# A change to a kernel

A Trainium2 kernel in Tile. Each change is traced through the code before it is run; then its result is given, and at the end why.

## The inputs

The reference program's inputs, by name, type and shape:

~~~text
L0_attn_u: float32 [2, 1024, 1024]
L0_attn_Lambda_ri: float32 [64, 2]
L0_attn_p_ri: float32 [64, 2]
L0_attn_q_ri: float32 [64, 2]
L0_attn_Vc_ri: float32 [64, 64, 2]
L0_attn_Ct_ri: float32 [1, 64, 2]
L0_attn_Bp: float32 [64, 1]
L0_attn_D: float32 [1]
L0_attn_log_step: float32 [1]
L0_ffn_gate_qweight: int32 [128, 2752]
L0_ffn_gate_scales: float32 [8, 2752]
L0_ffn_gate_qzeros: int32 [8, 344]
L0_ffn_gate_g_idx: int32 [1024]
L0_ffn_up_qweight: int32 [128, 2752]
L0_ffn_up_scales: float32 [8, 2752]
L0_ffn_up_qzeros: int32 [8, 344]
L0_ffn_up_g_idx: int32 [1024]
L0_ffn_down_qweight: int32 [344, 1024]
L0_ffn_down_scales: float32 [21, 1024]
L0_ffn_down_qzeros: int32 [21, 128]
L0_ffn_down_g_idx: int32 [2752]
~~~

## The kernel

This version passes the check below. Parts that the changes do not touch are left out, as marked.

~~~python
import math
from contextlib import ExitStack
import concourse.bass as bass
import concourse.tile as tile
from concourse import mybir
from concourse.masks import make_identity
from concourse._compat import with_exitstack
F32 = mybir.dt.float32
BF16 = mybir.dt.bfloat16
I32 = mybir.dt.int32
U8 = mybir.dt.uint8
F32R = mybir.dt.float32r
AF = mybir.ActivationFunctionType
ALU = mybir.AluOpType
AX = mybir.AxisListType
PSUM = bass.MemoryType.PSUM
DRAM = bass.MemoryType.DRAM
P = 128
HID = 1024
INTER = 2752
TOK = 2048
TB = 512
NT = TB // P
NC = HID // P
NF = (INTER + P - 1) // P
GK = 8
GD = 21
TW = 6
WIDE = INTER // P
HALF = INTER - WIDE * P
WAVES = [list(range(3 * w, 3 * w + 3)) for w in range(5)] + [[15, 16], [17, 18], [19, 20]]
STEPS = [(w, g) for w in range(len(WAVES)) for g in range(GK)]
NH = HID // 512
NST = 64
EPS = 1e-5
# ... lines 36 to 38 left out
ROUND = 12582912.0
def width(f):
    return min(P, INTER - f * P)
@with_exitstack
def macaron_s4_kernel(
# ... lines 44 to 57 left out
    gate_idx,
    up_qw,
    up_s,
    up_qz,
    up_idx,
    down_qw,
    down_s,
    down_qz,
    down_idx,
    c_rows,
    c_half,
    c_dft,
    c_eight,
    c_shift,
    c_row,
    out,
):
    nc = tc.nc
    u = u.flatten_outer_dims()
    out = out.flatten_outer_dims()
    const = ctx.enter_context(tc.tile_pool(name="const", bufs=1))
    small = ctx.enter_context(tc.tile_pool(name="small", bufs=2))
    xpool = ctx.enter_context(tc.tile_pool(name="x", bufs=10))
    xtpool = ctx.enter_context(tc.tile_pool(name="xT", bufs=2))
    hpool = ctx.enter_context(tc.tile_pool(name="h", bufs=2 * NF))
    wpool = ctx.enter_context(tc.tile_pool(name="w", bufs=6))
    gpool = ctx.enter_context(tc.tile_pool(name="g", bufs=2))
    ypool = ctx.enter_context(tc.tile_pool(name="y", bufs=4))
    apool = ctx.enter_context(tc.tile_pool(name="acc", bufs=6, space=PSUM))
    ppool = ctx.enter_context(tc.tile_pool(name="ps", bufs=2, space=PSUM))
    dpool = ctx.enter_context(tc.tile_pool(name="dram", bufs=1, space=DRAM))
    def bank(name):
        return ppool.tile([P, 512], F32, tag="ps", name=name)
    def acc(name):
        return apool.tile([P, 512], F32, tag="acc", name=name)
    def t4(name):
        return xpool.tile([P, HID], F32, tag="x", name=name)
    def t2(name, dt=F32):
        return hpool.tile([P, 512], dt, tag="h", name=name)
    ident = const.tile([P, P], F32, tag="ident", name="ident")
    make_identity(nc, ident)
    row_t = const.tile([P, 1], F32, tag="row", name="row_t")
    shift_t = const.tile([P, 1], I32, tag="shift", name="shift_t")
    x = {}
    ln = {}
    def load_x(b, src):
        x[b] = []
        for t in range(NT):
            xt = t4(f"x_{b}_{t}")
            nc.sync.dma_start(xt, src[t])
            x[b].append(xt)
    def rows_of(dram, b):
        return [dram[bass.ds(b * TB + t * P, P), :] for t in range(NT)]
    def moments(b, k, then=None):
        name = f"{b}_{k}"
        stats = small.tile([P, NT, 2, 6], F32, tag="stats", name=f"stats_{name}")
        mv = small.tile([P, NT, 2], F32, tag="mv", name=f"mv_{name}")
        for t in range(NT):
            for i in range(2):
                nc.vector.bn_stats(stats[:, t, i, :], x[b][t][:, bass.ts(i, 512)])
            nc.vector.bn_aggr(mv[:, t, :], stats[:, t, :, :].rearrange("p a s -> p (a s)"))
            if then:
                then(t, mv[:, t, 0:1])
        ve = small.tile([P, NT], F32, tag="ve", name=f"ve_{name}")
        nc.vector.tensor_scalar(ve, mv[:, :, 1], EPS, None, ALU.add)
        r = small.tile([P, NT], F32, tag="r", name=f"r_{name}")
        half = small.tile([P, NT], I32, tag="half", name=f"half_{name}")
        nc.vector.tensor_scalar(half, ve.bitcast(I32), 1, None, ALU.logical_shift_right)
        nc.vector.tensor_scalar(
            r.bitcast(I32), half, -1.0, float(0x5F3759DF), ALU.mult, ALU.add
        )
        ln[b] = (mv, ve, r)
    def deviations(b, k, sign=1.0):
        mv, ve, r = ln.pop(b)
        e = small.tile([P, NT], F32, tag="e", name=f"e_{b}_{k}")
        for three in (3.0, 12.0, 768.0):
            nc.vector.tensor_tensor(e, r, r, ALU.mult)
            nc.vector.tensor_tensor(e, e, ve, ALU.mult)
            nc.vector.scalar_tensor_tensor(r, e, three, r, ALU.subtract, ALU.mult)
        nc.vector.tensor_scalar(r, r, -sign / 8192, None, ALU.mult)
        for t in range(NT):
            ln[b, t] = (mv[:, t, 0:1], r[:, t : t + 1], k)
    def normalized(b, t):
        m, r, k = ln[b, t]
        n = t4(f"xn_{b}_{k}_{t}")
        nc.vector.tensor_scalar(n, x[b][t], m, r, ALU.subtract, ALU.mult)
        return n
    def turned(n, half, name, bank=bank):
        ps = bank(name)
        for k in range(4):
            nc.tensor.transpose(ps[:, bass.ts(k, P)], n[:, bass.ts(4 * half + k, P)], ident)
        return ps.rearrange("p (c t) -> p c t", c=4)
    pieces = {}
    def turn(b, t, n, half, bank=bank):
        k = ln[b, t][2]
        if b not in pieces:
            pieces[b] = [
                xtpool.tile([P, NC, TB], F32R, tag="xT", name=f"xT{w}_{b}_{k}") for w in ("h", "l")
            ]
        hi, lo = (a[:, 4 * half : 4 * half + 4, bass.ts(t, P)] for a in pieces[b])
        ps = turned(n, half, f"pt_{b}_{k}_{t}_{half}", bank)
        nc.scalar.copy(hi, ps)
        nc.vector.tensor_tensor(lo, ps, hi.bitcast(F32), ALU.subtract)
    def warm():
        ps = bank("warm")
        for _ in range(32):
            nc.tensor.transpose(ps[:, :P], ident, ident)
    UNITS = 2 * WIDE + 1
    rat = const.tile([P, UNITS, GK], F32, tag="rat", name="rat")
    ratd = const.tile([P, NC, GD], F32, tag="ratd", name="ratd")
    s_gu = const.tile([P, UNITS, GK], F32, tag="s_gu", name="s_gu")
    s_dn = const.tile([P, NC, GD], F32, tag="s_dn", name="s_dn")
    z_dram = dpool.tile([2 * GK, INTER], BF16, tag="z", name="z_dram")
    zd_dram = dpool.tile([GD, HID], BF16, tag="zd", name="zd_dram")
    ok = const.tile([P, 8], F32, tag="ok", name="ok")
    flag = const.tile([1, 1], I32, tag="flag", name="flag")
    SEG = 8
    SEGD = 4
    def zero_points():
        n, nd = INTER // 8 // SEG, HID // 8 // SEGD
        z = t2("zq").bitcast(I32)[:, : n + nd]
        nc.gpsimd.memset(z, 0)
        for i, src in enumerate((gate_qz, up_qz)):
            own = slice(GK * SEG * i, GK * SEG * (i + 1))
            nc.scalar.dma_start(z[own, :n], src.rearrange("g (s n) -> (g s) n", s=SEG))
        nc.scalar.dma_start(z[: GD * SEGD, n:], down_qz.rearrange("g (s n) -> (g s) n", s=SEGD))
        zi = t4("zi").bitcast(I32)[:, : 8 * (n + nd)]
        for k in range(8):
            nc.vector.tensor_scalar(
                zi.rearrange("p (a k) -> p k a", k=8)[:, k, :],
                z,
                4 * k,
                15,
                ALU.logical_shift_right,
                ALU.bitwise_and,
            )
        tab = t2("ztab").bitcast(BF16)[:, : 8 * (n + nd)]
        nc.vector.tensor_scalar(tab, zi, 1.0, None, ALU.add)
        nc.scalar.dma_start(z_dram.rearrange("g (s n) -> (g s) n", s=SEG), tab[:, : 8 * n])
        nc.scalar.dma_start(
            zd_dram.rearrange("g (s n) -> (g s) n", s=SEGD), tab[: GD * SEGD, 8 * n :]
        )
    def inverse(inv, s, name):
        sq = t2(f"sq_{name}")[:, : s.shape[1]]
        nc.vector.tensor_tensor(sq, s, s, ALU.mult)
        nc.vector.scalar_tensor_tensor(inv, sq, 2.0**-60, s, ALU.is_lt, ALU.add)
        nc.vector.reciprocal(inv, inv)
    def scales(k0, k1, queue=nc.sync):
        n = k1 - k0
        row = t4(f"srow_{k0}")
        for m, src in enumerate((gate_s, up_s)):
            queue.dma_start(row[m * GK : (m + 1) * GK, : n * P], src[:, k0 * P : k1 * P])
        ps = bank(f"ps_s{k0}")
        u0, u1 = 2 * k0, 2 * k1
        for k in range(n):
            nc.tensor.transpose(
                ps[:, bass.ts(k, 2 * GK)], row[: 2 * GK, bass.ts(k, P)], ident[: 2 * GK, : 2 * GK]
            )
        if k1 == WIDE:
            row = t2("srow_half")
            for m, src in enumerate((gate_s, up_s)):
                queue.dma_start(row[:GK, m * HALF : (m + 1) * HALF], src[:, WIDE * P :])
            nc.tensor.transpose(ps[:, bass.ts(2 * n, GK)], row[:GK, :P], ident[:GK, :GK])
            u1 = UNITS
        s = s_gu[:, u0:u1]
        flat = lambda a: a.rearrange("p u g -> p (u g)")
        nc.vector.tensor_copy(flat(s), ps[:, : (u1 - u0) * GK])
        inv = t2(f"inv_{k0}")[:, : (u1 - u0) * GK]
        inverse(inv, flat(s), k0)
        own = rat[:, u0:u1]
        inv = inv.rearrange("p (u g) -> p u g", g=GK)
        nc.vector.tensor_tensor(own[:, :, : GK - 1], s[:, :, : GK - 1], inv[:, :, 1:], ALU.mult)
        nc.vector.tensor_copy(own[:, :, GK - 1 :], s[:, :, GK - 1 :])
    def scales_down():
        ps = bank("ps_d")
        for i in range(2):
            row = t2(f"drow_{i}")
            nc.sync.dma_start(row[:GD], down_s[:, bass.ts(i, 512)])
            for k in range(4):
                nc.tensor.transpose(
                    ps[:, bass.ts(4 * i + k, GD)], row[:GD, bass.ts(k, P)], ident[:GD, :GD]
                )
        n = NC * GD
        flat = s_dn.rearrange("p c g -> p (c g)")
        nc.vector.tensor_copy(flat, ps[:, :n])
        inv = t2("inv_d")[:, :n]
        inverse(inv, flat, "d")
        inv = inv.rearrange("p (c g) -> p c g", c=NC)
# ... lines 246 to 249 left out
    def in_range(s, col):
        n = s.shape[1]
        sq = t2(f"rs_{col}")[:, :n]
        nc.vector.tensor_tensor(sq, s, s, ALU.mult)
        for k, (op, lim) in enumerate(((ALU.is_ge, 2.0**-60), (ALU.is_le, 2.0**60))):
            t = t2(f"rg_{col}_{k}")[:, :n]
            nc.vector.tensor_scalar(t, sq, lim, None, op)
            nc.vector.tensor_reduce(ok[:, col + k : col + k + 1], t, AX.X, ALU.min)
    def in_order():
        nc.gpsimd.memset(ok, 1.0)
        in_range(s_gu.rearrange("p u g -> p (u g)"), 0)
        in_range(s_dn.rearrange("p c g -> p (c g)"), 2)
        ix = t4("ix")
        for dst, src, o in ((row_t, c_row, HID - 2), (shift_t.bitcast(F32), c_shift.bitcast(F32), HID - 1)):
            nc.sync.dma_start(ix[:, o : o + 1], src)
# ... lines 265 to 271 left out
        nc.sync.dma_start(raw[full : full + 1, 2, : INTER - full * P], down_idx[full * P :].unsqueeze(0))
        f = t4("ixf")[:32, : 3 * P].rearrange("p (i k) -> p i k", i=3)
        nc.vector.tensor_copy(f, raw)
        nc.vector.tensor_scalar(f, f, float(GD - 1), None, ALU.min)
        want = small.tile([32, 1], F32, tag="want", name="want")
# ... lines 277 to 282 left out
        all_ok = small.tile([P, 1], F32, tag="all_ok", name="all_ok")
        nc.vector.tensor_reduce(all_ok, ok[:, 0:6], AX.X, ALU.min)
        ps = bank("ps_ok")
        nc.tensor.matmul(ps[:1, :1], all_ok, ok[:, 6:7], start=True, stop=True)
        nc.vector.tensor_scalar(flag, ps[:1, :1], P - 0.5, None, ALU.is_lt)
    def units(w):
        got = [2 * f + i for i in range(2) for f in WAVES[w]]
        return got + [2 * WIDE] * (w == len(WAVES) - 1)
    width_of = lambda w: len(units(w)) * P
    w_q = [
        dpool.tile([HID, width_of(w)], F32, tag=f"wq{w}", name=f"wq{w}") for w in range(len(WAVES))
    ]
    wd_q = [dpool.tile([INTER, 512], F32, tag=f"wdq{a}", name=f"wdq{a}") for a in range(NH)]
    def columns(w):
        f0, f1 = WAVES[w][0], WAVES[w][-1] + 1
        got = [(i, f0 * P, f1 * P) for i in range(2)]
        if w == len(WAVES) - 1:
            got += [(i, WIDE * P, INTER) for i in range(2)]
        o = 0
        for i, lo, hi in got:
            yield slice(o, o + hi - lo), i, lo, hi
            o += hi - lo
    packed = {}
    NIBBLES = 0x0F0F0F0F
    def fetch(w):
        raw = t4(f"raw_{w}").bitcast(I32)[:, : width_of(w)]
        for own, i, lo, hi in columns(w):
            nc.sync.dma_start(raw[:, own], (gate_qw, up_qw)[i][:, lo:hi])
        packed[w] = [raw, None]
    def fetch_zeros(w):
        z = t4(f"z_{w}").bitcast(BF16)[:, : width_of(w)]
        for own, i, lo, hi in columns(w):
            src = z_dram[GK * i : GK * i + GK, lo:hi]
            nc.sync.dma_start(z[:, own], src.unsqueeze(1).to_broadcast([GK, 16, hi - lo]))
        packed[w][1] = z
    def bytes_of(raw, even):
        nc.vector.tensor_scalar(even, raw, NIBBLES, None, ALU.bitwise_and)
        nc.vector.tensor_scalar(raw, raw, 4, NIBBLES, ALU.logical_shift_right, ALU.bitwise_and)
        view = lambda a: a.bitcast(U8).rearrange("p (n k) -> p k n", k=4)
        return view(even), view(raw)
    def split(w):
        raw = packed[w][0]
        even = t4(f"even_{w}").bitcast(I32)[:, : width_of(w)]
        packed[w][0] = bytes_of(raw, even)
    def dequantize(w, j):
        parts, z = packed[w]
        q = wpool.tile([P, width_of(w)], F32R, tag="w", name=f"q_{w}_{j}")
        src = parts[j % 2][:, j // 2, :]
        nc.vector.tensor_tensor(q, src, z, ALU.subtract)
        dst = w_q[w].rearrange("(r j) n -> j r n", j=8)[j]
        nc.sync.dma_start(dst, q.bitcast(F32))
        if j == 7:
            packed.pop(w)
    def fetch_down(a, rt):
        n = min(P, INTER // 8 - rt * P)
        cs = bass.ts(a, 512)
        both = t4(f"rawd_{a}_{rt}").bitcast(I32)[:n].rearrange("p (i n) -> p i n", i=2)
        nc.sync.dma_start(both[:, 0], down_qw[rt * P : rt * P + n, cs])
        z = t4(f"zd_{a}_{rt}").bitcast(BF16)[:n, :512]
        g0 = 8 * rt
        full = min(8, GD - g0)
        src = zd_dram[g0 : g0 + full, cs]
        nc.sync.dma_start(z[: 16 * full], src.unsqueeze(1).to_broadcast([full, 16, 512]))
        if n > 16 * full:
            rest = n - 16 * full
            nc.sync.dma_start(z[16 * full :], zd_dram[GD - 1 : GD, cs].to_broadcast([rest, 512]))
        packed[a, rt] = (both, z)
    def split_down(a, rt):
        both, z = packed[a, rt]
        packed[a, rt] = (bytes_of(both[:, 0], both[:, 1]), z)
    def dequantize_down(a, rt, j):
        parts, z = packed[a, rt]
        n = z.shape[0]
        q = wpool.tile([P, 512], F32R, tag="w", name=f"qd_{a}_{rt}_{j}")[:n]
        nc.vector.tensor_tensor(q, parts[j % 2][:, j // 2, :], z, ALU.subtract)
        rows = wd_q[a][8 * P * rt : 8 * P * rt + 8 * n]
        nc.sync.dma_start(rows.rearrange("(r j) n -> j r n", j=8)[j], q.bitcast(F32))
        if j == 7:
            packed.pop((a, rt))
    def first_weights(up, dn, at):
        for w in range(1, len(WAVES)):
            s0 = 8 * w - 12
            at(up, max(0, s0 - 3), lambda w=w: (fetch(w), fetch_zeros(w)))
            at(up, max(0, s0 - 1), lambda w=w: split(w))
            for j in range(8):
                s = s0 + j if w > 1 else j // 2
                at(up, s, lambda w=w, j=j: dequantize(w, j))
        s0 = len(STEPS) - 12
        when = lambda n: (up, s0 + n) if n < 12 else (dn, (5 * (n - 12)) // 6)
        for n in range(6 * 8):
            k, j = divmod(n, 8)
            a, rt = divmod(k, 3)
            if j == 0:
                at(*when(max(0, n - 3)), lambda a=a, rt=rt: fetch_down(a, rt))
                at(*when(max(0, n - 1)), lambda a=a, rt=rt: split_down(a, rt))
            at(*when(n), lambda a=a, rt=rt, j=j: dequantize_down(a, rt, j))
    AHEAD = 3
    def load_w(j, s):
        w, g = STEPS[s]
        t = wpool.tile([P, width_of(w)], F32R, tag="w", name=f"w_{j}_{s}")
        nc.sync.dma_start(t.bitcast(F32), w_q[w][bass.ts(g, P), :])
        return t
    def load_down(j, a, f):
        t = wpool.tile([P, 512], F32R, tag="w", name=f"wd_{j}_{a}_{f}")
        m = width(f)
        for o in range(0, P, m):
            nc.sync.dma_start(t[o : o + m].bitcast(F32), wd_q[a][f * P : f * P + m, :])
        return t
    h = {}
    def scaled(on_act, dst, src, sc):
        if on_act:
            nc.scalar.activation(dst, src, AF.Copy, scale=sc)
        else:
            nc.vector.tensor_tensor(dst, src, sc.to_broadcast([P, TB]), ALU.mult)
    def gate_up(j, b, hooks):
        hi, lo = pieces.pop(b)
        ps = {}
        ready = {s: load_w(j, s) for s in range(AHEAD)}
        for s, (wi, g) in enumerate(STEPS):
            if s + AHEAD < len(STEPS):
                ready[s + AHEAD] = load_w(j, s + AHEAD)
            for hook in hooks.get(s, ()):
                hook()
            w = ready.pop(s)
            fs = WAVES[wi]
            n = len(fs)
            order = [(2 * f + i, i * n + u) for u, f in enumerate(fs) for i in range(2)]
            if wi == len(WAVES) - 1:
                order.append((2 * WIDE, 2 * n))
            for pos, (unit, col) in enumerate(order):
                if g == 0:
                    ps[unit] = acc(f"pg_{j}_{unit}")
                p = ps[unit]
                for k, part in enumerate((lo, hi)):
                    nc.tensor.matmul(
                        p,
                        w[:, bass.ts(col, P)],
                        part[:, g, :],
                        start=(g == 0 and k == 0),
                        stop=(g == GK - 1 and k == 1),
                        skip_group_check=True,
                    )
                if g < GK - 1:
                    on_act = unit % 2 == 0 or (j == 0 and pos == 1)
                    if unit == 2 * WIDE:
                        on_act = g % 2 == 0
                    scaled(on_act, p, p, rat[:, unit, g : g + 1])
                elif unit == 2 * WIDE:
                    gated_half(j, ps.pop(unit))
                elif unit % 2:
                    gated(j, unit // 2, ps.pop(unit - 1), ps.pop(unit))
    def gated(j, f, pg, pu):
        g = gpool.tile([P, TB], F32, tag="g", name=f"g_{j}_{f}")
        nc.scalar.activation(g, pg, AF.Silu, scale=rat[:, 2 * f, GK - 1 :])
        hf = gpool.tile([P, TB], F32, tag="hf", name=f"hf_{j}_{f}")
        last = rat[:, 2 * f + 1, GK - 1 :]
        nc.vector.scalar_tensor_tensor(hf, pu, last, g, ALU.mult, ALU.mult)
        hi = hpool.tile([P, TB], F32R, tag="h", name=f"hh_{j}_{f}")
        nc.gpsimd.tensor_copy(hi, hf)
        lo = hpool.tile([P, TB], F32R, tag="h", name=f"hl_{j}_{f}")
        nc.gpsimd.tensor_tensor(lo, hf, hi.bitcast(F32), ALU.subtract)
        h[f] = (hi, lo)
    def gated_half(j, p):
        last = rat[:, 2 * WIDE, GK - 1 :]
        low, high = slice(0, HALF), slice(HALF, P)
        g = gpool.tile([P, TB], F32, tag="g", name=f"g_{j}_half")
        nc.scalar.activation(g[high], p[low], AF.Silu, scale=last[low])
        hf = gpool.tile([P, TB], F32, tag="hf", name=f"hf_{j}_half")
        nc.vector.scalar_tensor_tensor(hf[high], p[high], last[high], g[high], ALU.mult, ALU.mult)
        both = hpool.tile([P, TB], F32R, tag="h", name=f"hb_{j}")
        nc.vector.tensor_copy(both[high], hf[high])
        nc.vector.tensor_tensor(both[low], hf[high], both[high].bitcast(F32), ALU.subtract)
        h[WIDE] = (both,)
    yT = {}
    def down(j, b, hooks):
        steps = [(a, f) for a in range(NH) for f in range(NF)]
        ready = {d: load_down(j, *steps[d]) for d in range(AHEAD)}
        for d, (a, f) in enumerate(steps):
            if d + AHEAD < len(steps):
                ready[d + AHEAD] = load_down(j, *steps[d + AHEAD])
            for hook in hooks.get(d, ()):
                hook()
            w = ready.pop(d)
            if f == 0:
                ps = [acc(f"po_{j}_{a}_{c}") for c in range(4)]
            for c in range(4):
                for k, part in enumerate(reversed(h[f])):
                    nc.tensor.matmul(
                        ps[c],
                        w[:, bass.ts(c, P)],
                        part,
                        start=(f == 0 and k == 0),
                        stop=(f == NF - 1),
                        skip_group_check=True,
                    )
                on_act = c % 2 == 0 or (j == 0 and c == 1 and f % 4 < 3)
                if f < GD - 1:
                    scaled(on_act, ps[c], ps[c], ratd[:, 4 * a + c, f : f + 1])
                elif f == NF - 1:
                    y = ypool.tile([P, TB], F32, tag="y", name=f"y_{j}_{a}_{c}")
                    scaled(on_act, y, ps[c], ratd[:, 4 * a + c, GD - 1 :])
                    yT[a, c] = y
        h.clear()
    def back(b, a, t):
        ps = bank(f"pb_{b}_{a}_{t}")
        for c in range(4):
            nc.tensor.transpose(ps[:, bass.ts(c, P)], yT[a, c][:, bass.ts(t, P)], ident)
        part = x[b][t][:, bass.ts(a, 512)]
        nc.vector.tensor_tensor(part, part, ps, ALU.add)
    toeplitz = const.tile([P, HID], F32, tag="toeplitz", name="toeplitz")
    k_dram = dpool.tile([1, P - 1 + HID], F32, tag="k", name="k_dram")
    s4 = {}
    def s4_poles():
        vc = t4("s4_vc").rearrange("p (c m) -> p c m", c=8)
        free = vc[:, 4:8, :].rearrange("p c m -> p (c m)")
        used = [0]
        def tiny(n=1, dt=F32):
            used[0] += n
            return free[:, used[0] - n : used[0]].bitcast(dt)
        vec = tiny(8).rearrange("p (v c) -> p v c", c=2)
        vcr = vc[:, 0:2, :].rearrange("p c m -> p (c m)")[:, : 2 * NST]
# ... lines 504 to 510 left out
        nc.sync.dma_start(ls, log_step.partition_broadcast(P))
        rows = [t4("s4_sin"), t4("s4_cos")]
        for i in range(2):
            nc.sync.dma_start(rows[i], c_rows[i].partition_broadcast(P))
# ... lines 515 to 533 left out
        nc.vector.tensor_scalar(neg, vec[:, 0, :], -1.0, None, ALU.mult)
        dr = t4("s4_dr")
        nc.scalar.activation(dr, cs, AF.Copy, scale=neg[:, 0:1])
        di = sn
        nc.scalar.activation(di, sn, AF.Copy, scale=alpha)
        yield
        nc.vector.scalar_tensor_tensor(di, cs, neg[:, 1:2], di, ALU.mult, ALU.add)
# ... lines 541 to 543 left out
        yield
        sq = t4("s4_sq")
        nc.vector.tensor_tensor(sq, di, di, ALU.mult)
        yield
# ... lines 548 to 584 left out
    def s4_roots():
        ps = bank("s4_sums")
        for c in range(NC):
            nc.tensor.matmul(
                ps[:, 8 * c : 8 * c + 8],
                s4["poles"][:, bass.ts(c, P)],
# ... lines 591 to 593 left out
            )
        work = t4("s4_work")
        used = [0]
        def tiny(n):
            used[0] += n
            return work[:, used[0] - n : used[0]]
        sums = tiny(8 * NC).rearrange("p (c k) -> p c k", k=8)
        nc.vector.tensor_copy(sums.rearrange("p c k -> p (c k)"), ps[:, : 8 * NC])
# ... lines 602 to 610 left out
        def op(o, l, r, f):
            if o not in tmp:
                tmp[o] = tiny(NC)
            nc.vector.tensor_tensor(tmp[o], l, r, f)
            return tmp[o]
        mul, add, sub = ALU.mult, ALU.add, ALU.subtract
        yield
# ... lines 618 to 645 left out
    def s4_response():
        tables = [t4("s4_tc"), t4("s4_ts")]
        for i in range(2):
            nc.sync.dma_start(tables[i], c_dft[:, i, :])
        ps = bank("s4_k")
        for r in range(8):
            for i in range(2):
                nc.tensor.matmul(
                    ps[:, r : r + 1],
                    tables[i].rearrange("p (a r) -> p r a", r=8)[:, r, :],
# ... lines 656 to 658 left out
                )
        k = t4("s4_response")
        d, none = k[:1, 8:9], k[:1, P : 2 * P - 1]
        nc.sync.dma_start(d, dskip.unsqueeze(0))
# ... lines 663 to 668 left out
    def s4_toeplitz():
        both = [t4("s4_rows"), t4("s4_turn")]
        rows, turn = both[0], both[1][:, :P]
        nc.gpsimd.memset(turn, 0.0)
        nc.gpsimd.affine_select(
            out=turn,
            in_=turn,
            pattern=[[1, P]],
# ... lines 677 to 681 left out
        first = k_dram[:]
# ... lines 683 to 691 left out
    def s4_tables():
        yield from s4_poles()
        yield
        yield from s4_roots()
        yield
        s4_response()
        yield
        s4_toeplitz()
# ... lines 700 to 715 left out
    def turn_whole(n, name):
        s = t4(name).rearrange("p (c t) -> p c t", c=NC)
        for half in range(2):
            ps = turned(n, half, f"{name}_{half}")
            dst = s[:, 4 * half : 4 * half + 4, :]
            if half:
                nc.vector.tensor_copy(dst, ps)
            else:
                nc.scalar.copy(dst, ps)
        return s
    def general():
        w_f = [
            dpool.tile([P, 2, NC, width(f)], F32, tag=f"wf{f}", name=f"wf{f}") for f in range(NF)
        ]
        wd_f = [dpool.tile([width(f), HID], F32, tag=f"wdf{f}", name=f"wdf{f}") for f in range(NF)]
        def one_hot(dst, idx_dram, n, groups, packed, name):
            raw = t4(f"ix_{name}")
            i = raw[:, :n].bitcast(I32)
            nc.sync.dma_start(i, idx_dram.partition_broadcast(P))
            f = t4(f"if_{name}")[:, :n]
            nc.vector.tensor_copy(f, i)
            neg = raw[:, :n]
# ... lines 738 to 744 left out
        def gather_table(dst, s_dram, z_dram, groups, n, name):
            s = t4(f"s_{name}")[:, :n]
            nc.gpsimd.memset(s, 0.0)
            for k in range(3):
                nc.sync.dma_start(s[32 * k : 32 * k + groups, :], s_dram)
            z = small.tile([P, P], I32, tag="z", name=f"z_{name}")[96:P, : n // 8]
# ... lines 751 to 759 left out
            for k in range(1, 3):
                for lo in range(k, 3):
                    rows = slice(32 * lo, 32 * lo + 32)
                    nc.vector.tensor_tensor(s[rows, :], s[rows, :], dst[rows, :], ALU.subtract)
                    nc.vector.tensor_copy(dst[rows, :], s[rows, :])
        def table(s_dram, z_dram, groups, n, name):
            tab = t2(f"tab_{name}").bitcast(BF16)
            gather_table(tab[:, :n], s_dram, z_dram, groups, n, name)
            return tab
        def weights(part, lhsT_of, rhs_of, n, parts, name):
            view = lambda ps: ps[: part.shape[0], : n * parts]
            for what, rows, op in (("z", slice(96, P), ALU.subtract), ("s", slice(0, 96), ALU.mult)):
                ps = bank(f"p{what}_{name}")
                for k in range(parts):
                    lhsT = lhsT_of(k)[rows]
                    nc.tensor.matmul(
                        ps[: lhsT.shape[1], k * n : (k + 1) * n],
                        lhsT,
# ... lines 778 to 780 left out
                    )
                src = part.bitcast(I32) if what == "z" else part
                nc.vector.tensor_tensor(part, src, view(ps), op)
        oh = []
        for i, ix in enumerate((gate_idx, up_idx)):
            o = t2(f"oh_{i}").bitcast(BF16)
            one_hot(o, ix, HID, GK, True, f"{i}")
            oh.append(o)
        for f in range(NF):
# ... lines 790 to 798 left out
            for i, src in enumerate((gate_qw, up_qw)):
                qw = t2(f"qw_{f}_{i}").bitcast(I32)[:, :m]
                nc.sync.dma_start(qw, src[:, f * P : f * P + m])
                for a in range(2):
                    w = t2(f"w1_{f}_{i}_{a}")[:, : 4 * m]
                    for j in range(4):
                        nc.vector.tensor_scalar(
# ... lines 806 to 825 left out
        for c0 in range(0, INTER, HID):
            n = min(HID, INTER - c0)
            o = t2(f"ohd_{c0}").bitcast(BF16)
            one_hot(o[:, :n], down_idx[c0 : c0 + n], n, GD, False, f"d{c0}")
            ohd.append(o)
        for f in range(NF):
            m = width(f)
            wd = t4(f"wd1_{f}")
            wi = wd.bitcast(I32)[:m]
            for k in range(8):
# ... lines 836 to 849 left out
        def packed_rows(n, t, xt, name):
            for half in range(2):
                ps = bank(f"{name}_{t}_{half}")
                for k in range(4):
                    src = n.rearrange("p (r j) -> p j r", j=NC)[:, 4 * half + k, :]
                    nc.tensor.transpose(ps[:, bass.ts(k, P)], src, ident)
                for k in range(4):
                    nc.vector.tensor_copy(xt[4 * half + k][:, bass.ts(t, P)], ps[:, bass.ts(k, P)])
        def feed_forward(b, k):
            moments(b, k)
            deviations(b, k)
            xt = [t2(f"xt_{b}_{k}_{c}") for c in range(NC)]
            for t in range(NT):
                packed_rows(normalized(b, t), t, xt, f"pp_{b}_{k}")
            hs = []
            for f in range(NF):
                m = width(f)
                got = []
                for i in range(2):
                    ps = acc(f"pf_{b}_{k}_{f}_{i}")
                    for a in range(2):
                        w = t2(f"wl_{b}_{k}_{f}_{i}_{a}").rearrange("p (j n) -> p j n", j=4)
                        w = w[:, :, :m]
                        nc.sync.dma_start(w, w_f[f][:, i, 4 * a : 4 * a + 4, :])
                        for j in range(4):
                            c = 4 * a + j
                            nc.tensor.matmul(
                                ps[:m], w[:, j, :], xt[c], start=(c == 0), stop=(c == NC - 1)
                            )
                    got.append(ps)
                g = gpool.tile([P, TB], F32, tag="g", name=f"gf_{b}_{k}_{f}")
                nc.scalar.activation(g[:m], got[0][:m], AF.Silu)
                hf = t2(f"hf_{b}_{k}_{f}")
                nc.vector.tensor_tensor(hf[:m], g[:m], got[1][:m], ALU.mult)
                hs.append(hf)
            for t0 in range(0, NT, 2):
                ps = {(t, nh): acc(f"pd_{b}_{k}_{t}_{nh}") for t in (t0, t0 + 1) for nh in range(2)}
                for f in range(NF):
                    m = width(f)
                    wd = t4(f"wdl_{b}_{k}_{t0}_{f}")
                    nc.sync.dma_start(wd[:m], wd_f[f])
                    for (t, nh), p in ps.items():
                        nc.tensor.matmul(
                            p,
                            hs[f][:m, bass.ts(t, P)],
# ... lines 895 to 901 left out
        for _ in s4_tables():
            pass
        for b in range(TOK // TB):
# ... lines 905 to 907 left out
            deviations(b, 2)
            for t in range(NT):
                s = turn_whole(normalized(b, t), f"gt_{b}_{t}")
                convolve(b, t, lambda c: s[:, c, :], f"g{b}_{t}")
            feed_forward(b, 3)
            for t, dst in enumerate(rows_of(out, b)):
                nc.sync.dma_start(dst, x[b][t])
            x.pop(b)
    x_dram = [dpool.tile([P, HID], F32, tag=f"xs{t}", name=f"xs{t}") for t in range(TOK // P)]
    saved = lambda b: x_dram[b * NT : (b + 1) * NT]
    JOBS = [(0, 1), (1, 1), (0, 3), (1, 3), (2, 1), (3, 1), (2, 3), (3, 3)]
    def fast():
        for j, (b, k) in enumerate(JOBS):
            prev = JOBS[j - 1] if j else None
            after = JOBS[j + 1] if j + 1 < len(JOBS) else None
            up, dn = {}, {}
            def at(hooks, s, f):
                hooks.setdefault(s, []).append(f)
            if prev:
                pb, pk = prev
                for t in range(NT):
                    at(up, t, lambda t=t: back(pb, 1, t))
                if pk == 1:
                    late = 30 if j == 1 else 0
                    at(up, 4, lambda: moments(pb, 2))
                    at(up, 5, lambda: deviations(pb, 2))
                    s4x, s4n = {}, {}
                    def norm(t):
                        s4n[t] = normalized(pb, t)
                    def swap(t):
                        s4x[t] = turn_whole(s4n.pop(t), f"st_{pb}_{t}")
                    def conv(t):
                        s = s4x.pop(t)
                        convolve(pb, t, lambda c: s[:, c, :], f"{pb}_{t}")
                    for t in range(NT):
                        at(up, late + 8 + 4 * t, lambda t=t: norm(t))
                        at(up, late + 10 + 4 * t, lambda t=t: swap(t))
                        at(up, late + 12 + 4 * t, lambda t=t: conv(t))
                    at(up, late + 27, lambda: moments(pb, 3))
                    at(up, late + 28, lambda: deviations(pb, 3))
                    def save():
                        for t, dst in enumerate(saved(pb)):
                            nc.sync.dma_start(dst, x[pb][t])
                    at(up, late + 28, save)
                else:
                    def store():
                        for t, dst in enumerate(rows_of(out, pb)):
                            nc.sync.dma_start(dst, x[pb][t])
                        x.pop(pb)
                    at(up, 4, store)
            if j == 0:
                for s, k0, k1 in ((2, 3, 11), (12, 11, 19), (20, 19, WIDE)):
                    at(up, s, lambda k0=k0, k1=k1: scales(k0, k1))
                at(up, 28, scales_down)
                first_weights(up, dn, at)
            if j == 1:
                tables = s4_tables()
                for s in range(2, 42):
                    at(up, s, lambda: next(tables, None))
            if j == 2:
                at(up, 30, in_order)
            if after:
                ab, ak = after
                if ak == 1:
                    at(up, 55 if j == 0 else 6, lambda: load_x(ab, rows_of(u, ab)))
                    stage, o = (dn, 0) if j == 0 else (up, 44)
                    at(stage, o, lambda: moments(ab, 1))
                    at(stage, o + 1, lambda: deviations(ab, 1))
                an = {}
                def anorm(t):
                    an[t] = normalized(ab, t)
                o = 3 if j == 0 else 0
                for t in range(NT):
                    at(dn, o + 1 + 4 * t, lambda t=t: anorm(t))
                    at(dn, o + 2 + 4 * t, lambda t=t: turn(ab, t, an[t], 0))
                    at(dn, o + 4 + 4 * t, lambda t=t: turn(ab, t, an[t], 1))
            at(dn, 21, lambda: load_x(b, rows_of(u, b) if k == 1 else saved(b)))
            for t in range(NT):
                at(dn, NF + 5 + 4 * t, lambda t=t: back(b, 0, t))
            gate_up(j, b, up)
            down(j, b, dn)
        b = JOBS[-1][0]
        for t, dst in enumerate(rows_of(out, b)):
            back(b, 1, t)
            nc.sync.dma_start(dst, x[b][t])
    zero_points()
    x[0] = [t4(f"x_0_{t}") for t in range(NT)]
    for t, src in enumerate(rows_of(u, 0)):
        nc.sync.dma_start(x[0][t], src)
        if t == 1:
            fetch(0)
    warm()
    scales(0, 3, nc.scalar)
    split(0)
    fetch_zeros(0)
    first = []
    def less_mean(t, m):
        n = t4(f"xn_0_1_{t}")
        nc.scalar.activation(n, x[0][t], AF.Identity, bias=m, scale=-1.0)
        first.append(n)
    moments(0, 1, less_mean)
    deviations(0, 1, -1.0)
    for i in range(8):
        dequantize(0, i)
    for t in range(NT):
        nc.scalar.activation(first[t], first[t], AF.Copy, scale=ln[0, t][1])
        turn(0, t, first[t], 0, acc)
    for t in range(NT):
        turn(0, t, first[t], 1)
    x.pop(0)
    fast()
    x.clear()
    other = nc.values_load(flag)
    with tc.If(other > 0):
        general()
_INS = [
    "L0_attn_u",
    "L0_attn_Lambda_ri",
    "L0_attn_p_ri",
    "L0_attn_q_ri",
    "L0_attn_Vc_ri",
    "L0_attn_Ct_ri",
    "L0_attn_Bp",
    "L0_attn_D",
    "L0_attn_log_step",
    "L0_ffn_gate_qweight",
    "L0_ffn_gate_scales",
    "L0_ffn_gate_qzeros",
    "L0_ffn_gate_g_idx",
    "L0_ffn_up_qweight",
# ... lines 1038 to 1045 left out
_OUTS = [((2, 1024, 1024), "float32")]
def _constants():
    import numpy as _np
    L = HID
# ... lines 1050 to 1052 left out
    half = _np.stack([_np.cos(a), _np.sin(a)]).reshape(2, NC, P).transpose(2, 0, 1)
    turn = 2 * _np.pi * ((_np.arange(P)[:, None] * k[None, :]) % L) / L
    dft = _np.stack([_np.cos(turn), _np.sin(turn)], axis=1)
    e = _np.arange(8)
    r = (e[:, None, None] - e[None, :, None]) * e[None, None, :]
# ... lines 1058 to 1060 left out
    f = lambda v: _np.ascontiguousarray(v, dtype=_np.float32)
    return {
        "c_rows": f(rows),
        "c_half": f(half),
# ... lines 1065 to 1069 left out
def kernel(**inputs):
    import numpy as _np
    import concourse.bacc as _bacc
    import concourse.tile as _tile
    from concourse import mybir as _mybir
    from concourse.bass_utils import run_bass_kernel_spmd as _run
    nc = _bacc.Bacc("TRN2", target_bir_lowering=False, num_devices=1)
# ... lines 1077 to 1079 left out
    for name, a in given.items():
        arrays[f"in_{name}_dram"] = a
        args.append(
            nc.dram_tensor(
# ... lines 1084 to 1086 left out
    for i, (shape, dtype) in enumerate(_OUTS):
        dt = _mybir.dt.from_np(_np.dtype(dtype))
        args.append(nc.dram_tensor(f"out_{i}_dram", shape, dt, kind="ExternalOutput").ap())
# ... lines 1090 to 1092 left out
    got = tuple(r.results[0][f"out_{i}_dram"] for i in range(len(_OUTS)))
    return got[0]
~~~

## The check

Each version is built for the chip and then run in the instruction-level simulator with its race detector on. The run must end, and the outputs must be finite and agree with the reference within bounds. A version can fail by a data race, a semaphore race, a deadlock, NaN or inf, wrong values, a read of memory that it has not written, or a refusal by the build. The simulator fills memory that was never written with NaN and refuses most reads of bytes that still belong to an earlier tile. Tile gives a tile its slot at its first write; tiles of one tag take their slots in the order in which the code first writes them, while other ready work may be reordered; a deadlock over slots is found when the kernel is built.

## Change 1, to the kernel above

~~~diff
--- before.py
+++ after.py
@@ -73,6 +73,20 @@
     out,
 ):
     nc = tc.nc
+    def in_written_order(*engines):
+        last = {}
+        for ins in list(nc.cur_bb.bb.instructions):
+            if ins.engine in engines:
+                if ins.engine in last:
+                    tc.add_manual_dep(
+                        ins,
+                        last[ins.engine],
+                        mybir.DependencyInfo(
+                            mybir.DependencyClass.NoSync, mybir.DependencyReason.DATA
+                        ),
+                        reason="written order",
+                    )
+                last[ins.engine] = ins.name
     u = u.flatten_outer_dims()
     out = out.flatten_outer_dims()
     const = ctx.enter_context(tc.tile_pool(name="const", bufs=1))
@@ -158,10 +172,6 @@
         ps = turned(n, half, f"pt_{b}_{k}_{t}_{half}", bank)
         nc.scalar.copy(hi, ps)
         nc.vector.tensor_tensor(lo, ps, hi.bitcast(F32), ALU.subtract)
-    def warm():
-        ps = bank("warm")
-        for _ in range(32):
-            nc.tensor.transpose(ps[:, :P], ident, ident)
     UNITS = 2 * WIDE + 1
     rat = const.tile([P, UNITS, GK], F32, tag="rat", name="rat")
     ratd = const.tile([P, NC, GD], F32, tag="ratd", name="ratd")
@@ -204,7 +214,7 @@
         nc.vector.reciprocal(inv, inv)
     def scales(k0, k1, queue=nc.sync):
         n = k1 - k0
-        row = t4(f"srow_{k0}")
+        row = t4(f"srow_{k0}") if n > 4 else t2(f"srow_{k0}")
         for m, src in enumerate((gate_s, up_s)):
             queue.dma_start(row[m * GK : (m + 1) * GK, : n * P], src[:, k0 * P : k1 * P])
         ps = bank(f"ps_s{k0}")
@@ -302,6 +312,7 @@
         for i, lo, hi in got:
             yield slice(o, o + hi - lo), i, lo, hi
             o += hi - lo
+    first_tile = wpool.tile([P, width_of(0)], F32R, tag="w", name="w_0_0")
     packed = {}
     NIBBLES = 0x0F0F0F0F
     def fetch(w):
@@ -310,7 +321,7 @@
             nc.sync.dma_start(raw[:, own], (gate_qw, up_qw)[i][:, lo:hi])
         packed[w] = [raw, None]
     def fetch_zeros(w):
-        z = t4(f"z_{w}").bitcast(BF16)[:, : width_of(w)]
+        z = t2(f"z_{w}").bitcast(BF16)[:, : width_of(w)]
         for own, i, lo, hi in columns(w):
             src = z_dram[GK * i : GK * i + GK, lo:hi]
             nc.sync.dma_start(z[:, own], src.unsqueeze(1).to_broadcast([GK, 16, hi - lo]))
@@ -331,6 +342,8 @@
         nc.vector.tensor_tensor(q, src, z, ALU.subtract)
         dst = w_q[w].rearrange("(r j) n -> j r n", j=8)[j]
         nc.sync.dma_start(dst, q.bitcast(F32))
+        if w == 0:
+            nc.sync.dma_start(first_tile[j:P:8].bitcast(F32), q[: P // 8].bitcast(F32))
         if j == 7:
             packed.pop(w)
     def fetch_down(a, rt):
@@ -365,7 +378,7 @@
             at(up, max(0, s0 - 3), lambda w=w: (fetch(w), fetch_zeros(w)))
             at(up, max(0, s0 - 1), lambda w=w: split(w))
             for j in range(8):
-                s = s0 + j if w > 1 else j // 2
+                s = s0 + j if w > 1 else (1, 2, 2, 3, 3, 3, 4, 4)[j]
                 at(up, s, lambda w=w, j=j: dequantize(w, j))
         s0 = len(STEPS) - 12
         when = lambda n: (up, s0 + n) if n < 12 else (dn, (5 * (n - 12)) // 6)
@@ -378,6 +391,8 @@
             at(*when(n), lambda a=a, rt=rt, j=j: dequantize_down(a, rt, j))
     AHEAD = 3
     def load_w(j, s):
+        if j == s == 0:
+            return first_tile
         w, g = STEPS[s]
         t = wpool.tile([P, width_of(w)], F32R, tag="w", name=f"w_{j}_{s}")
         nc.sync.dma_start(t.bitcast(F32), w_q[w][bass.ts(g, P), :])
@@ -395,7 +410,7 @@
         else:
             nc.vector.tensor_tensor(dst, src, sc.to_broadcast([P, TB]), ALU.mult)
     def gate_up(j, b, hooks):
-        hi, lo = pieces.pop(b)
+        hi, lo = pieces[b]
         ps = {}
         ready = {s: load_w(j, s) for s in range(AHEAD)}
         for s, (wi, g) in enumerate(STEPS):
@@ -423,7 +438,7 @@
                         skip_group_check=True,
                     )
                 if g < GK - 1:
-                    on_act = unit % 2 == 0 or (j == 0 and pos == 1)
+                    on_act = unit % 2 == 0 or (j == 0 and pos == 1 and g % 4 < 3)
                     if unit == 2 * WIDE:
                         on_act = g % 2 == 0
                     scaled(on_act, p, p, rat[:, unit, g : g + 1])
@@ -431,6 +446,7 @@
                     gated_half(j, ps.pop(unit))
                 elif unit % 2:
                     gated(j, unit // 2, ps.pop(unit - 1), ps.pop(unit))
+        pieces.pop(b)
     def gated(j, f, pg, pu):
         g = gpool.tile([P, TB], F32, tag="g", name=f"g_{j}_{f}")
         nc.scalar.activation(g, pg, AF.Silu, scale=rat[:, 2 * f, GK - 1 :])
@@ -959,6 +975,8 @@
                 for s, k0, k1 in ((2, 3, 11), (12, 11, 19), (20, 19, WIDE)):
                     at(up, s, lambda k0=k0, k1=k1: scales(k0, k1))
                 at(up, 28, scales_down)
+                for t in range(NT):
+                    at(up, t, lambda t=t: turn(0, t, first[t], 1))
                 first_weights(up, dn, at)
             if j == 1:
                 tables = s4_tables()
@@ -996,26 +1014,29 @@
         nc.sync.dma_start(x[0][t], src)
         if t == 1:
             fetch(0)
-    warm()
-    scales(0, 3, nc.scalar)
-    split(0)
     fetch_zeros(0)
     first = []
     def less_mean(t, m):
         n = t4(f"xn_0_1_{t}")
         nc.scalar.activation(n, x[0][t], AF.Identity, bias=m, scale=-1.0)
         first.append(n)
+        if t == 1:
+            split(0)
+        if t == 2:
+            scales(0, 3, nc.scalar)
     moments(0, 1, less_mean)
     deviations(0, 1, -1.0)
     for i in range(8):
         dequantize(0, i)
-    for t in range(NT):
-        nc.scalar.activation(first[t], first[t], AF.Copy, scale=ln[0, t][1])
-        turn(0, t, first[t], 0, acc)
-    for t in range(NT):
-        turn(0, t, first[t], 1)
+    for t in range(NT + 1):
+        if t < NT:
+            nc.scalar.activation(first[t], first[t], AF.Copy, scale=ln[0, t][1])
+        if t:
+            turn(0, t - 1, first[t - 1], 0, acc)
+    in_written_order(mybir.EngineType.Activation)
     x.pop(0)
     fast()
+    in_written_order(mybir.EngineType.DVE)
     x.clear()
     other = nc.values_load(flag)
     with tc.If(other > 0):
~~~

### Trace

1. The hunks in order.
   - `in_written_order` adds same-engine NoSync edges.
   - `warm` goes.
   - `row` in `scales` and `z` in `fetch_zeros` may move from tag "x" to tag "h".
   - `first_tile` is a new tile of tag "w", filled by eight extra DMAs and returned by `load_w(0, 0)`.
   - The wave 1 dequantize steps become (1,2,2,3,3,3,4,4).
   - `pieces` is popped after the `gate_up` loop.
   - `on_act` gains `g % 4 < 3`.
   - The half 1 turns become hooks at steps 0..3.
   - The preamble is reordered, and the ordering helper is called for Activation and then for DVE.

2. Direction of the edges. Could each instruction be made to precede its predecessor? The call passes `ins` first and `last[ins.engine]` second. The described form is from the dependent instruction to the one it follows, as `issue_after` adds edges from later instructions to `ins`. So `ins` follows the previous one, and no backward edge appears. Whether a NoSync edge could replace an existing waiting edge between the same pair is builder behaviour that nothing printed settles. The Trainium skill's Vector page warns that same-engine read-after-write needs a semaphore, so this stays a residual risk and not a finding.

3. `warm` wrote one "ps" bank that nothing read. Its removal leaves no reader without a writer.

4. Widths. `srow_0` has n = 3, so 384 columns in 512. The chunks 3..11 and 11..19 have n = 8 and stay in `t4`. The chunk 19..21 has n = 2, so 256 columns. The BF16 view of a `t2` tile has 1024 columns. `width_of` is 768, 512 or 640 (last wave: 4 + 1 units), so every z fits.

5. Can z tiles exhaust the 44 slots of "h"? Job 0 ends with 2·21 + 1 = 43 held h tiles. The last z has s0 = 44, is fetched at step 41, and is last read at 51. By then waves 0..5 have given 17 pairs, so 34 tiles, plus z. `scales_down` at 28 adds four short ones when waves 0..2 hold 18. It closes.

6. Contents of `first_tile`. `w_q[0]` row 8r + j holds q_j partition r. Step g = 0 needs rows 0..127, so r = 0..15. The new DMA writes `first_tile[j:P:8]`, partitions j, j+8, ..., j+120, from `q[: P // 8]`, partitions 0..15: partition 8r + j receives q_j[r]. For j = 0 the last is 120, for j = 7 it is 127. All 128 partitions and 768 columns are written before `return first_tile` is used. The partition step lies in dim 0 with contiguous columns, so the rule that a DMA takes its partition from dim 0 is kept. Both sides are viewed F32, so no cast occurs on the SP queue.

7. Slots of "w", six. Written order: q_0_0, first_tile, q_0_1..q_0_7, w_0_1, w_0_2, w_0_3. The q tiles are freed by their store DMAs and the small copy. Before the step 0 matmuls, first_tile and three loads are live. At step 1 the live ones are w1..w4 and one q; at step 2, w2..w5 and a q or two, each freed by its own DMA. No wait needs a later reader.

8. Is `w_q[1]` complete before it is loaded? Wave 1 begins at step 8, and `load_w(0, 8)` is written at s = 5. The last two `dequantize(1, j)` are now hooks of s = 4, before it. Wave 2 is stored at 4..11 and loaded from s = 13. The load follows in written order, so the DRAM dependency is tracked.

9. Half 1 of `pieces`. Does any matmul read chunk 4..7 early? `part[:, g, :]` at step s < 8 reads chunk s over all 512 tokens. Hooks t = 0..3 write chunks 4..7 for token block t at step t, before that step's matmuls. Step 4 is the first read of chunk 4, so all four blocks exist. `pieces[b]` remains present because the pop moved after the loop. `ln[0, t][2]` gives k and is not replaced in job 0's `gate_up`. Later jobs build `pieces[ab]` in `down`, after the pop.

10. PSUM. The half 0 turns take "acc" tiles, freed before the six wave 0 units take six. The hooks take "ps", whose two banks are shared with `scales` at step 2, each freed by its readers. Their `first_mm` clears touch other banks than the open groups. Moving one scaling at g = 3 or 7 from ACT to DVE keeps one PSUM tensor operand, an SBUF scalar and an fp32 output; at g = 7 that branch is not taken.

11. Slots of "x", ten, in the preamble: zi, x_0_0, x_0_1, raw_0, x_0_2, x_0_3, xn0, xn1, even_0, xn2, then xn3. The eleventh waits for zi, freed by the `tab` operation, which comes earlier on DVE. During steps 0..3: four `first` tiles, raw_1, even_1, raw_2, srow_3, even_2 make nine, after raw_0 and even_0 are freed by `dequantize(0, 7)`. It closes.

12. Does a fixed DVE order deadlock over "x" in job 0's `down`? At d = 20 the sixth fetch (n = 37) makes x_1 four and two pairs four: 8. At d = 21 `load_x(0)` wants four more, total 12. x_0_2 and x_0_3 must wait for the fifth pair, freed by n = 39 at d = (5·27)//6 = 22. That is DVE work written before any DVE reader of x_0 (`back` at d = 27), and the stalled loads are SP DMAs, which this change does not chain. So DVE reaches n = 39. The count disagrees with ten but resolves without a cycle.

13. ACT order in the preamble. The z_dram store waits for DVE `tab`; `less_mean(0)` waits for `bn_aggr`; the scale loads follow `less_mean(2)`. DVE in written order does zi, tab, statistics 0 and 1, split, statistics 2, then the scales copy, which waits for PE, which waits for those loads. Every wait points backwards in written order. ACT scaling of `first[t]` precedes `turn(0, t, ...)` for each t in the loop to NT, and t = 4 only turns block 3.

14. In job 1 the `s4_tables` generator shares "x" with four x_0 tiles under the new DVE order. Its slot lifetimes are partly left out, so a cycle there cannot be counted. The printed parts show stages of few live tiles, and `norm` starts only at step 38.

15. Weighing. No printed line gives a fault. The riskiest new access is the read of `first_tile` by the first matmuls; it is closed by `first_tile[j:P:8]` covering all partitions for j = 0..7. Deadlock or lost waits from the DVE chain are the remaining possibilities, and they rest on unseen lines or builder behaviour. The forecast is that the version passes.

Verdict before the run: it passes the check (chance of passing: 80 in 100).

### Result

The version passed the check.

## Why change 1 passed

A near version deadlocked:

~~~text
DeadlockException: Deadlock detected!
Tile xTh_0_1_292 (needed by I-299, InstTensorCopy from kernel.py::173) is waiting for a slot of tag 'xT' of pool 'xT' (bufs=2); all of that tag's slots are held by xTh_0_1_254, xTl_0_1_255.
If the tiles on a line above must be live at the same time, raise bufs= for their tag or give some of them another tag.
  line 1110, in kernel: with _tile.TileContext(nc) as tc:
~~~

From that version to this one:

~~~diff
--- before.py
+++ after.py
@@ -215,5 +215,5 @@
     def scales(k0, k1, queue=nc.sync):
         n = k1 - k0
-        row = t4(f"srow_{k0}")
+        row = t4(f"srow_{k0}") if n > 4 else t2(f"srow_{k0}")
         for m, src in enumerate((gate_s, up_s)):
             queue.dma_start(row[m * GK : (m + 1) * GK, : n * P], src[:, k0 * P : k1 * P])
@@ -322,5 +322,5 @@
         packed[w] = [raw, None]
     def fetch_zeros(w):
-        z = t4(f"z_{w}").bitcast(BF16)[:, : width_of(w)]
+        z = t2(f"z_{w}").bitcast(BF16)[:, : width_of(w)]
         for own, i, lo, hi in columns(w):
             src = z_dram[GK * i : GK * i + GK, lo:hi]
@@ -379,5 +379,5 @@
             at(up, max(0, s0 - 1), lambda w=w: split(w))
             for j in range(8):
-                s = s0 + j if w > 1 else (1, 2, 3, 3, 4, 4, 5, 5)[j]
+                s = s0 + j if w > 1 else (1, 2, 2, 3, 3, 3, 4, 4)[j]
                 at(up, s, lambda w=w, j=j: dequantize(w, j))
         s0 = len(STEPS) - 12
@@ -411,5 +411,5 @@
             nc.vector.tensor_tensor(dst, src, sc.to_broadcast([P, TB]), ALU.mult)
     def gate_up(j, b, hooks):
-        hi, lo = pieces.pop(b)
+        hi, lo = pieces[b]
         ps = {}
         ready = {s: load_w(j, s) for s in range(AHEAD)}
@@ -447,4 +447,5 @@
                 elif unit % 2:
                     gated(j, unit // 2, ps.pop(unit - 1), ps.pop(unit))
+        pieces.pop(b)
     def gated(j, f, pg, pu):
         g = gpool.tile([P, TB], F32, tag="g", name=f"g_{j}_{f}")
~~~

The easiest break was the delayed second half of the turns. In job 0 `turn(0, t, first[t], 1)` now runs as a hook at steps 0..3, inside `gate_up`. `turn` allocates a new pair of tag "xT" whenever `if b not in pieces` holds, and that tag has two slots, both filled by the first pair. `hi, lo = pieces[b]` leaves the entry in place, so the hooks write chunks 4..7 of the pair that the matmuls read. All four token blocks are written before step 4 first reads chunk 4. The closing `pieces.pop(b)` lets block 0's later k = 3 job get a fresh pair.

The near version had `hi, lo = pieces.pop(b)` first. The step 0 hook then asked for `xTh_0_1_292` at I-299, an InstTensorCopy, likely `nc.scalar.copy(hi, ps)`. The message names the holders as `xTh_0_1_254` and `xTl_0_1_255`. They stay live because the matmuls written after the hook still read them, and in the fixed DVE order scalings that later ones of these matmuls need stand behind the hook's `lo` subtraction, which waits for the blocked copy, so no slot comes free. The deciding rule, from the code and the message, is that a tag's slots must cover its tiles live together. With more slots, those matmuls would have read never-written chunks 4..7 of the old pair (not run).

On a chip. No chip run of this version is shown, and a pass in the simulator leaves that open.

The trace in hindsight. The forecast was right. Step 9 decided it, naming the moved pop as what keeps `pieces[b]` present, though it did not say that an early pop would allocate a second pair. Step 12 is false at "x_1 four and two pairs four: 8" and "total 12": the last `anorm` is at d = 16 and nothing reads x_1 afterwards before its reload, so d = 20 has four live tiles and `load_x(0)` makes eight, within ten. Its wait for the fifth pair does not arise. The result settles step 2's doubt on edge direction and lost waits for this build and simulator run, and step 14's on a slot cycle. Step 14 rested on left-out lines and a guess.

To carry over. When work that fills a tile is moved into hooks of the loop that reads it, check that the lookup still finds the original tile at each hook, and that its entry is dropped before a later job needs a new one.
